# Exchange of the two PSUM banks among the A, R and U stages of the gated layer, with signal table and waits to match

A Trainium2 kernel in raw Bass, reviewed for correctness before it was run.

## The reference

~~~python
import numpy as np
import jax
import jax.numpy as jnp
def _softmax(x, axis=-1):
    return jax.nn.softmax(x, axis=axis)
def _gelu(x):
    return jax.nn.gelu(x, approximate=True)
def _silu(x):
    return jax.nn.silu(x)
def _sigmoid(x):
    return jax.nn.sigmoid(x)
def _layernorm(x, axis=-1, eps=1e-05):
    m = jnp.mean(x, axis=axis, keepdims=True)
    v = jnp.var(x, axis=axis, keepdims=True)
    return (x - m) / jnp.sqrt(v + eps)
def _scatter_add(tgt, idx, src, axis=0):
    return tgt.at[idx].add(src)
def _segment_sum(src, seg, n):
    return jax.ops.segment_sum(src, seg, n)
kernel_name = 'mk_adj_resnorm_d4_adj_r2_29c656'
def setup_inputs(seed: int=0):
    np.random.seed(seed)
    _w = jnp.asarray
    def _rec_inputs():
        import jax
        import jax.numpy as jnp
        _gk = jax.random.key(seed)
        x = -0.0002928 + 1 * jax.random.normal(jax.random.fold_in(_gk, 1), (16, 512, 128), jnp.float32)
        _w = (1.0 + jnp.arange(512, dtype=jnp.float32)) ** (-0.5)
        _w = _w / _w.mean()
        _pij = jnp.clip(0.0078125 * _w[:, None] * _w[None, :], 0.0, 1.0)
        _a = jax.random.uniform(jax.random.fold_in(_gk, 2), (512, 512)) < _pij
        _a = jnp.logical_or(_a, jnp.swapaxes(_a, -1, -2))
        _a = jnp.logical_or(_a, jnp.eye(512, dtype=bool))
        _af = _a.astype(jnp.float32)
        _af = _af * jax.random.uniform(jax.random.fold_in(_gk, 3), (512, 512), jnp.float32, 0.05, 1)
        adj = _af
        return (x, adj)
    x, adj = _rec_inputs()
    def _L0_gnn_setup():
        import jax, jax.numpy as jnp
        import numpy as np
        B, N, D = (32, 512, 128)
        TIME_STEP = 5
        key = jax.random.key(seed)
        ks = jax.random.split(key, 12)
        s2 = 1.0 / np.sqrt(2 * D)
        s1 = 1.0 / np.sqrt(D)
        return {'input': jax.random.normal(ks[0], (B, N, D), jnp.float32), 'in_matrix': jax.random.uniform(ks[1], (N, N), jnp.float32), 'out_matrix': jax.random.uniform(ks[2], (N, N), jnp.float32), 'w3_w': jax.random.normal(ks[3], (D, 2 * D), jnp.float32) * s2, 'w3_b': jnp.zeros((D,), jnp.float32), 'u3_w': jax.random.normal(ks[4], (D, D), jnp.float32) * s1, 'u3_b': jnp.zeros((D,), jnp.float32), 'w4_w': jax.random.normal(ks[5], (D, 2 * D), jnp.float32) * s2, 'w4_b': jnp.zeros((D,), jnp.float32), 'w5_w': jax.random.normal(ks[6], (D, 2 * D), jnp.float32) * s2, 'w5_b': jnp.zeros((D,), jnp.float32), 'u5_w': jax.random.normal(ks[7], (D, D), jnp.float32) * s1, 'u5_b': jnp.zeros((D,), jnp.float32), 'time_step': TIME_STEP}
    _L0_gnn_all = _L0_gnn_setup()
    _L0_gnn_in = {k: v for k, v in _L0_gnn_all.items() if k in ('w3_w', 'w3_b', 'u3_w', 'u3_b', 'w4_w', 'w4_b', 'w5_w', 'w5_b', 'u5_w', 'u5_b')}
    del _L0_gnn_all
    def _L1_gnn_setup():
        import jax, jax.numpy as jnp
        import numpy as np
        B, N, F_IN, F_OUT, ORDERS = (32, 1024, 128, 128, 2)
        NUM_MATRICES = 2 * ORDERS + 1
        def _cheb_hops(x0, A, orders):
            hops = []
            x1 = jnp.einsum('bnf,nw->bwf', x0, A)
            hops.append(x1)
            xk_1, xk_2 = (x1, x0)
            for _ in range(2, orders + 1):
                x2 = 2.0 * jnp.einsum('bnf,nw->bwf', xk_1, A) - xk_2
                hops.append(x2)
                xk_1, xk_2 = (x2, xk_1)
            return hops
        key = jax.random.key(seed)
        k1, k2, k3, k4, k5 = jax.random.split(key, 5)
        X = jax.random.normal(k1, (B, N, F_IN), dtype=jnp.float32)
        A1 = jax.random.uniform(k2, (N, N), dtype=jnp.float32) * (2.0 / N)
        A2 = jax.random.uniform(k3, (N, N), dtype=jnp.float32) * (2.0 / N)
        stdv = 1.0 / np.sqrt(F_OUT)
        Theta1 = jax.random.uniform(k4, (F_IN * NUM_MATRICES, F_OUT), dtype=jnp.float32, minval=-stdv, maxval=stdv)
        bias = jax.random.uniform(k5, (F_OUT,), dtype=jnp.float32, minval=-stdv, maxval=stdv)
        return {'X': X, 'A1': A1, 'A2': A2, 'Theta1': Theta1, 'bias': bias}
    _L1_gnn_all = _L1_gnn_setup()
    _L1_gnn_in = {k: v for k, v in _L1_gnn_all.items() if k in ('Theta1', 'bias')}
    del _L1_gnn_all
    def _L2_gnn_setup():
        import jax, jax.numpy as jnp
        import numpy as np
        B, N, D = (4, 4096, 128)
        key = jax.random.key(seed)
        kx, ka, kq, kk, kv = jax.random.split(key, 5)
        x = jax.random.normal(kx, (B, N, D), dtype=jnp.float32)
        mask = (jax.random.uniform(ka, (N, N)) < 0.05).astype(jnp.float32)
        A_shape = jnp.clip(mask + jnp.eye(N, dtype=jnp.float32), 0.0, 1.0)
        q = jax.random.normal(kq, (D, D), dtype=jnp.float32)
        k = jax.random.normal(kk, (D, D), dtype=jnp.float32)
        v = jax.random.normal(kv, (D, D), dtype=jnp.float32)
        return {'x': x, 'A_shape': A_shape, 'q': q, 'k': k, 'v': v}
    _L2_gnn_all = _L2_gnn_setup()
    _L2_gnn_in = {k: v for k, v in _L2_gnn_all.items() if k in ('q', 'k', 'v')}
    del _L2_gnn_all
    def _L3_gnn_setup():
        import jax, jax.numpy as jnp
        import numpy as np
        B, N, F_IN, F_OUT, K = (16, 1024, 128, 128, 3)
        def _scaled_laplacian(adj):
            n = adj.shape[0]
            A = adj * (1.0 - jnp.eye(n, dtype=adj.dtype))
            deg = A.sum(axis=1)
            safe = jnp.where(deg > 0, deg, 1.0)
            dinv = jnp.where(deg > 0, 1.0 / jnp.sqrt(safe), 0.0)
            return -(dinv[:, None] * A * dinv[None, :])
        key = jax.random.key(seed)
        k1, k2, k3, _ = jax.random.split(key, 4)
        x = jax.random.normal(k1, (B, N, F_IN), dtype=jnp.float32)
        adj = jax.random.uniform(k2, (N, N), dtype=jnp.float32)
        Ws = jax.random.normal(k3, (K, F_IN, F_OUT), dtype=jnp.float32) / np.float32(np.sqrt(F_IN))
        bias = jnp.zeros((F_OUT,), dtype=jnp.float32)
        return {'x': x, 'adj': adj, 'Ws': Ws, 'bias': bias}
    _L3_gnn_all = _L3_gnn_setup()
    _L3_gnn_in = {k: v for k, v in _L3_gnn_all.items() if k in ('Ws', 'bias')}
    del _L3_gnn_all
    return {'x': x, 'adj': adj, 'L0_gnn_w3_w': _L0_gnn_in['w3_w'], 'L0_gnn_w3_b': _L0_gnn_in['w3_b'], 'L0_gnn_u3_w': _L0_gnn_in['u3_w'], 'L0_gnn_u3_b': _L0_gnn_in['u3_b'], 'L0_gnn_w4_w': _L0_gnn_in['w4_w'], 'L0_gnn_w4_b': _L0_gnn_in['w4_b'], 'L0_gnn_w5_w': _L0_gnn_in['w5_w'], 'L0_gnn_w5_b': _L0_gnn_in['w5_b'], 'L0_gnn_u5_w': _L0_gnn_in['u5_w'], 'L0_gnn_u5_b': _L0_gnn_in['u5_b'], 'L1_gnn_Theta1': _L1_gnn_in['Theta1'], 'L1_gnn_bias': _L1_gnn_in['bias'], 'L2_gnn_q': _L2_gnn_in['q'], 'L2_gnn_k': _L2_gnn_in['k'], 'L2_gnn_v': _L2_gnn_in['v'], 'L3_gnn_Ws': _L3_gnn_in['Ws'], 'L3_gnn_bias': _L3_gnn_in['bias']}
def reference(x, adj, L0_gnn_w3_w, L0_gnn_w3_b, L0_gnn_u3_w, L0_gnn_u3_b, L0_gnn_w4_w, L0_gnn_w4_b, L0_gnn_w5_w, L0_gnn_w5_b, L0_gnn_u5_w, L0_gnn_u5_b, L1_gnn_Theta1, L1_gnn_bias, L2_gnn_q, L2_gnn_k, L2_gnn_v, L3_gnn_Ws, L3_gnn_bias):
    import jax
    import jax.numpy as jnp
    def _L0_gnn_ref(input, in_matrix, out_matrix, w3_w, w3_b, u3_w, u3_b, w4_w, w4_b, w5_w, w5_b, u5_w, u5_b, time_step):
        import jax, jax.numpy as jnp
        import numpy as np
        B, N, D = (32, 512, 128)
        TIME_STEP = 5
        def step(h, _):
            m_in = jnp.einsum('nm,bmd->bnd', in_matrix, h)
            m_out = jnp.einsum('nm,bmd->bnd', out_matrix, h)
            av = jnp.concatenate([m_in, m_out], axis=-1)
            u3 = h @ u3_w.T + u3_b
            z = jax.nn.sigmoid(av @ w3_w.T + w3_b + u3)
            r = jax.nn.sigmoid(av @ w4_w.T + w4_b + u3)
            hv = jnp.tanh(av @ w5_w.T + w5_b + (r * h @ u5_w.T + u5_b))
            h = (1.0 - z) * h + z * hv
            return (h, None)
        h, _ = jax.lax.scan(step, input, None, length=time_step)
        return h
    def _L1_gnn_ref(X, A1, A2, Theta1, bias):
        import jax, jax.numpy as jnp
        import numpy as np
        B, N, F_IN, F_OUT, ORDERS = (32, 1024, 128, 128, 2)
        NUM_MATRICES = 2 * ORDERS + 1
        def _cheb_hops(x0, A, orders):
            hops = []
            x1 = jnp.einsum('bnf,nw->bwf', x0, A)
            hops.append(x1)
            xk_1, xk_2 = (x1, x0)
            for _ in range(2, orders + 1):
                x2 = 2.0 * jnp.einsum('bnf,nw->bwf', xk_1, A) - xk_2
                hops.append(x2)
                xk_1, xk_2 = (x2, xk_1)
            return hops
        xs = [X] + _cheb_hops(X, A1, ORDERS) + _cheb_hops(X, A2, ORDERS)
        x = jnp.stack(xs, axis=2)
        b, n = (X.shape[0], X.shape[1])
        x = x.reshape(b, n, -1)
        out = jax.nn.relu(x @ Theta1 + bias)
        return out
    def _L2_gnn_ref(x, A_shape, q, k, v):
        import jax, jax.numpy as jnp
        import numpy as np
        B, N, D = (4, 4096, 128)
        input_dimension = x.shape[-1]
        Q = x @ q
        K = x @ k
        A = jnp.einsum('bnd,bmd->bnm', Q, K)
        A = A / jnp.sqrt(jnp.float32(input_dimension))
        A = jnp.tanh(A / 8.0) * 8.0
        A = jnp.exp(A) * A_shape
        A = A / jnp.sum(A, axis=-1, keepdims=True)
        out = A @ x @ v
        return out
    def _L3_gnn_ref(x, adj, Ws, bias):
        import jax, jax.numpy as jnp
        import numpy as np
        B, N, F_IN, F_OUT, K = (16, 1024, 128, 128, 3)
        def _scaled_laplacian(adj):
            n = adj.shape[0]
            A = adj * (1.0 - jnp.eye(n, dtype=adj.dtype))
            deg = A.sum(axis=1)
            safe = jnp.where(deg > 0, deg, 1.0)
            dinv = jnp.where(deg > 0, 1.0 / jnp.sqrt(safe), 0.0)
            return -(dinv[:, None] * A * dinv[None, :])
        L = _scaled_laplacian(adj)
        Tx0 = x
        out = jnp.einsum('bnf,fo->bno', Tx0, Ws[0])
        Tx1 = jnp.einsum('mn,bnf->bmf', L, Tx0)
        out = out + jnp.einsum('bnf,fo->bno', Tx1, Ws[1])
        for k in range(2, K):
            Tx2 = 2.0 * jnp.einsum('mn,bnf->bmf', L, Tx1) - Tx0
            out = out + jnp.einsum('bnf,fo->bno', Tx2, Ws[k])
            Tx0, Tx1 = (Tx1, Tx2)
        return out + bias
    x = _layernorm(x + _L0_gnn_ref(x, adj, adj, L0_gnn_w3_w, L0_gnn_w3_b, L0_gnn_u3_w, L0_gnn_u3_b, L0_gnn_w4_w, L0_gnn_w4_b, L0_gnn_w5_w, L0_gnn_w5_b, L0_gnn_u5_w, L0_gnn_u5_b, 5), axis=-1)
    x = _layernorm(x + _L1_gnn_ref(x, adj, adj, L1_gnn_Theta1, L1_gnn_bias), axis=-1)
    x = _layernorm(x + _L2_gnn_ref(x, adj, L2_gnn_q, L2_gnn_k, L2_gnn_v), axis=-1)
    x = _layernorm(x + _L3_gnn_ref(x, adj, L3_gnn_Ws, L3_gnn_bias), axis=-1)
    return x
_drawn_inputs = setup_inputs
def setup_inputs(seed=0):
    import zlib
    import numpy as np
    out = dict(_drawn_inputs(seed))
    spreads = {'L0_gnn_w3_b': (0.0, 0.1),
     'L0_gnn_u3_b': (0.0, 0.1),
     'L0_gnn_w4_b': (0.0, 0.356),
     'L0_gnn_w5_b': (0.0, 0.1),
     'L0_gnn_u5_b': (0.0, 0.1),
     'L3_gnn_bias': (0.0, 0.1)}
    factors = {'L1_gnn_bias': 2.961}
    for name, (base, spread) in spreads.items():
        noise = np.random.default_rng([zlib.crc32(name.encode()), seed]).standard_normal(out[name].shape)
        drawn = base * np.exp(spread * noise) if base else spread * noise
        out[name] = jnp.asarray(drawn.astype(out[name].dtype))
    for name, factor in factors.items():
        out[name] = (out[name] * factor).astype(out[name].dtype)
    return out
~~~

## The kernel before

This version failed with a data race:

~~~text
PsumBankConflict: PSUM bank conflict (core 0): PE WRITE(bank0_0) and the earlier DVE READ(bank0_0) both use PSUM bank 0, partitions 0-31, and nothing orders them: the earlier instruction is DVE instruction #104 and engine PE is only synchronized with DVE instructions through #103. Two engines may not access one 2048-byte PSUM bank within the same 32-partition quadrant at the same time, reads included and whether or not their bytes overlap (here partitions 0-127 on DVE and 0-127 on PE): the bank is one single-ported RAM per partition and the hardware does not arbitrate. On trn2 the NEFF runs to completion and NRT reports TRAINIUM_NC_ERROR_TYPE_PSUM_COLLISION (NRT_EXEC_COMPLETED_WITH_ERR, code 1004), a colliding read can return corrupted data and a colliding Activation or DVE write is mostly dropped; measured for every pairing of a PE write, an Activation read or write and a DVE read or write in one block, clean across quadrants and across banks. Order the two with a semaphore wait, or put them on different banks. (neuron-cc's scheduler fences such pairs, in a pass concourse does not run; Tile serializes the accesses to each PSUM bank.)
Prior Instruction I-2324 : DVE TensorTensor wait:S[n_hi_0]>=R[DVE_tmp_2321] out=[dt.float32r@n_lo0_set:[[512, 128], [1, 512]]] in=[dt.float32@bank0_0_set:[[512, 128], [1, 512]], dt.float32@n_hi0_set:[[512, 128], [1, 512]]] op=AluOpType.subtract  update:S[n_lo_0]++1
[cut]
~~~

~~~python
from contextlib import ExitStack
import concourse.bass as bass
from concourse import mybir
F32 = mybir.dt.float32
F32R = mybir.dt.float32r
ALU = mybir.AluOpType
ACT = mybir.ActivationFunctionType
AX_X = mybir.AxisListType.X
P = 128
LANES = 4
STEPS = 5
EPS = 1e-5
STAGES = [("X0", 0)]
for step in range(STEPS):
    STAGES += [("A", 0), ("R", 0), ("U", 0), ("T", 0) if step < STEPS - 1 else ("TL", 0)]
STAGES += [("XA", 1), ("Y", 1), ("YT", 1), ("Z", 1), ("ZT", 1)]
STAGES += [("X2", 2), ("G", 2), ("S", 0), ("S", 1), ("S", 2), ("S", 3), ("O", 2), ("V", 2), ("VT", 2)]
STAGES += [("XA", 3), ("Y", 3), ("YT", 3), ("Z", 3), ("ZT", 3)]
J = len(STAGES)
NORMS = [("TL", 0), ("ZT", 1), ("VT", 2), ("ZT", 3)]
GIVEN = {
    "bank0": ["X0", "A", "U", "T", "TL", "XA", "Y", "YT", "ZT", "X2", "S", "O", "VT"],
    "bank1": ["R", "U", "XA", "Z", "G", "O", "V"],
    "m_hi": ["A", "XA", "S", "O"],
    "t_hi": ["X0", "T", "XA", "X2"],
    "n_hi": ["X0", "T", "TL", "YT", ("ZT", 1), "VT"],
    "q_hi": ["R", "G"],
    "r_tanh": ["R", "S"],
    "s_exp": ["S"],
    "z_tanh": ["U"],
    "v_tanh": ["U"],
    "hT_copied": ["X0", "Y", "Z", "V"],
    "m_lo": ["A", "XA", "S", "O"],
    "t_lo": ["X0", "T", "XA", "X2"],
    "n_lo": ["X0", "T", "TL", "YT", ("ZT", 1), "VT"],
    "q_lo": ["R", "G"],
    "rh": ["R"],
    "v_minus_h": ["U"],
    "z_scaled": ["U"],
    "h_new": ["U"],
    "masked": ["S"],
    "recip": ["O"],
    "summed": NORMS,
    "stats": NORMS,
    "moments": NORMS,
    "normed": NORMS,
    "var_eps": NORMS,
    "rstd": NORMS,
    "e_sum": ["S"],
}
def given(signal, j):
    return sum(1 for s in STAGES[:max(j + 1, 0)] if s in GIVEN[signal] or s[0] in GIVEN[signal])
def back(slot, lane, lag):
    n = slot * LANES + lane - lag
    return n // LANES, n % LANES
class At:
    def __init__(self, j, g, i):
        self.j, self.g, self.i = j, g, i
    def upto(self, signal, j):
        n = given(signal, j) + self.g * given(signal, J - 1)
        if self.i is not None:
            n = n + self.i * (given(signal, 8) - given(signal, 4))
        return n
    def now(self, signal):
        return self.upto(signal, self.j)
    def before(self, signal):
        return self.upto(signal, self.j - 1)
def turns(first, last, g, i, lags, emit):
    for slot in range(first, last):
        for lane in range(LANES):
            for part in lags:
                s, k = back(slot, lane, part)
                if 0 <= s - k < J:
                    kind, layer = STAGES[s - k]
                    emit(kind, layer, part, k, At(s - k, g, i))
def schedule(engine, groups, lags, emit):
    with engine.Fori(0, groups) as g:
        turns(0, 5, g, None, lags, emit)
        with engine.Fori(0, STEPS - 2) as i:
            turns(5, 9, g, i, lags, emit)
        turns(5 + 4 * (STEPS - 2), J + LANES, g, None, lags, emit)
def resnorm_gnn(nc, x, adj, w3_w, w3_b, u3_w, u3_b, w4_w, w4_b, w5_w, w5_b, u5_w, u5_b,
                theta, bias1, q_w, k_w, v_w, ws, bias3, out):
    B, N, D = x.shape
    assert D == P and N % P == 0 and B % LANES == 0
    C = N // P
    GROUPS = B // LANES
    SCORE = 1.0 / (8.0 * float(D) ** 0.5)
    with ExitStack() as ctx:
        def sb(name, shape, dt=F32):
            return ctx.enter_context(nc.sbuf_tensor(name, shape, dt))
        def sem(name):
            return ctx.enter_context(nc.semaphore(name))
        def lanes(name, shape, dt=F32):
            return [sb(f"{name}{k}", shape, dt) for k in range(LANES)]
        At_f = sb("At_f", [P, C, N])
        adj_hi, adj_lo = sb("adj_hi", [P, C, N], F32R), sb("adj_lo", [P, C, N], F32R)
        adjT_hi, adjT_lo = sb("adjT_hi", [P, C, N], F32R), sb("adjT_lo", [P, C, N], F32R)
        lapT_hi, lapT_lo = sb("lapT_hi", [P, C, N], F32R), sb("lapT_lo", [P, C, N], F32R)
        ONES_W, W4, W34, W5, U3, U5H, T0, T1, T2, QK, VV, L0, L1, L2 = range(-1, 13)
        NW = 13
        w_hi, w_lo = sb("w_hi", [P, NW, P], F32R), sb("w_lo", [P, NW, P], F32R)
        ident = sb("ident", [P, P])
        ones = sb("ones", [P, P])
        cols = sb("cols", [P, 16])
        bias = sb("bias", [P, 4])
        BR, BZ, BV = range(3)
        neg_half = sb("neg_half", [P, C])
        eps = sb("eps", [P, C])
        zeros = sb("zeros", [P, N])
        deg = sb("deg", [P, 6, C])
        x_in = lanes("x_in", [P, C, P])
        x_nat = lanes("x_nat", [P, C, P])
        n_hi, n_lo = lanes("n_hi", [P, C, P], F32R), lanes("n_lo", [P, C, P], F32R)
        hT = lanes("hT", [P, N])
        t_hi, t_lo = lanes("t_hi", [P, N], F32R), lanes("t_lo", [P, N], F32R)
        m_hi, m_lo = lanes("m_hi", [P, N], F32R), lanes("m_lo", [P, N], F32R)
        q_hi, q_lo = lanes("q_hi", [P, N], F32R), lanes("q_lo", [P, N], F32R)
        r_buf, z_buf, v_buf = lanes("r_buf", [P, N]), lanes("z_buf", [P, N]), lanes("v_buf", [P, N])
        stats = lanes("stats", [P, C, 6])
        moments = lanes("moments", [P, C, 2])
        rstd = lanes("rstd", [P, 2, C])
        recip = lanes("recip", [P, C])
        bank0 = [ctx.enter_context(nc.psum_tensor(f"bank0_{k}", [P, N], F32)) for k in range(LANES)]
        bank1 = [ctx.enter_context(nc.psum_tensor(f"bank1_{k}", [P, N], F32)) for k in range(LANES)]
        sig = {s: [sem(f"{s}_{k}") for k in range(LANES)] for s in GIVEN}
        loaded = [sem(f"loaded_{k}") for k in range(LANES)]
        x_nat_free = [sem(f"x_nat_free_{k}") for k in range(LANES)]
        adj_loaded = sem("adj_loaded")
        w_loaded = sem("w_loaded")
        s_const = sem("s_const")
        s_ones = sem("s_ones")
        s_pe = sem("s_pe")
        s_dve = sem("s_dve")
        s_act = sem("s_act")
        s_pool = sem("s_pool")
        A_f = [r_buf[c] for c in range(C)]
        B_f = [z_buf[c] for c in range(C)]
        wraw = [x_nat[k] for k in range(LANES)]
        wsum = v_buf
        adj_rows = adj.rearrange("(c p) n -> p c n", p=P)
        x_rows = x.rearrange("b (c p) d -> b p c d", p=P)
        out_rows = out.rearrange("b (c p) d -> b p c d", p=P)
        block = ctx.enter_context(nc.Block())
        def raw(i):
            return wraw[i // C][:, i % C, :]
        R_W3A, R_W3B, R_W4A, R_W4B, R_W5A, R_W5B, R_U3, R_U5, R_Q, R_K = range(10)
        R_TH = 10
        ws_raw = hT[0]
        v_raw = hT[1]
        @block.sync
        def _(sp):
            for c in range(C):
                sp.dma_start(A_f[c][:], adj_rows[:, c, :]).then_inc(adj_loaded, 16)
            for dst, src in [(R_W3A, w3_w[:, 0:P]), (R_W3B, w3_w[:, P:2 * P]), (R_W4A, w4_w[:, 0:P]),
                             (R_W4B, w4_w[:, P:2 * P]), (R_W5A, w5_w[:, 0:P]), (R_W5B, w5_w[:, P:2 * P]),
                             (R_U3, u3_w), (R_U5, u5_w), (R_Q, q_w), (R_K, k_w)]:
                sp.dma_start(raw(dst), src).then_inc(w_loaded, 16)
            for t in range(5):
                sp.dma_start(raw(R_TH + t), theta[t * P:(t + 1) * P, :]).then_inc(w_loaded, 16)
            sp.dma_start(ws_raw[:, 0:3 * P].rearrange("p (k o) -> p k o", k=3),
                         ws.rearrange("k f o -> f k o")).then_inc(w_loaded, 16)
            sp.dma_start(v_raw[:, 0:P], v_w).then_inc(w_loaded, 16)
            for n, b in enumerate([w3_b, w4_b, w5_b, u3_b, u5_b, bias1, bias3]):
                sp.dma_start(cols[:, n:n + 1], b.rearrange("(p a) -> p a", a=1)).then_inc(w_loaded, 16)
            for k in range(LANES):
                sp.dma_start(x_in[k][:], x_rows[k]).then_inc(loaded[k], 16)
            with sp.Fori(0, GROUPS - 1) as g:
                for k in range(LANES):
                    sp.wait_ge(sig["summed"][k], g * len(NORMS) + 1)
                    src = x_rows[bass.ds(g * LANES + (k + LANES), 1)].rearrange("a p c d -> (a p) c d")
                    sp.dma_start(x_in[k][:], src).then_inc(loaded[k], 16)
                for k in range(LANES):
                    sp.wait_ge(sig["normed"][k], g * len(NORMS) + len(NORMS))
                    dst = out_rows[bass.ds(g * LANES + k, 1)].rearrange("a p c d -> (a p) c d")
                    sp.dma_start(dst, x_nat[k][:]).then_inc(x_nat_free[k], 16)
            for k in range(LANES):
                sp.wait_ge(sig["normed"][k], GROUPS * len(NORMS))
                sp.dma_start(out_rows[B - LANES + k], x_nat[k][:]).then_inc(x_nat_free[k], 16)
            for k in range(LANES):
                sp.wait_ge(x_nat_free[k], 16 * GROUPS + 1)
        W_ALL = 16 * (10 + 5 + 2 + 7)
        @block.tensor
        def _(pe):
            def three(dst, st_hi, st_lo, mv_hi, mv_lo, start, stop):
                pe.matmul(dst, st_hi, mv_hi, start=start, stop=False)
                pe.matmul(dst, st_hi, mv_lo, start=False, stop=False)
                return pe.matmul(dst, st_lo, mv_hi, start=False, stop=stop)
            pe.wait_ge(s_const, 1)
            pe.wait_ge(adj_loaded, 16 * C)
            for c in range(C):
                for r in range(C):
                    mm = pe.transpose(bank0[c][:, r * P:(r + 1) * P], A_f[r][:, c * P:(c + 1) * P], ident[:])
                mm.then_inc(s_pe, 1)
            pe.wait_ge(w_loaded, W_ALL)
            pe.wait_ge(s_dve, 2)
            for n, src in enumerate([wsum[0][:, 0:P], wsum[0][:, P:2 * P], wsum[0][:, 2 * P:3 * P], raw(R_U3)]):
                mm = pe.transpose(bank1[0][:, n * P:(n + 1) * P], src, ident[:])
            mm.then_inc(s_pe, 1)
            for n, src in enumerate([raw(R_U5), raw(R_Q), raw(R_K)]):
                mm = pe.transpose(bank1[1][:, n * P:(n + 1) * P], src, ident[:])
            mm.then_inc(s_pe, 1)
            pe.wait_ge(s_dve, 3)
            pe.matmul(bank1[2][:, 0:P], wsum[1][:, 0:P], wsum[1][:, P:2 * P], start=True, stop=True).then_inc(s_pe, 1)
            pe.wait_ge(s_dve, 4)
            pe.wait_ge(s_act, 1)
            for c in range(C):
                for r in range(C):
                    mm = pe.transpose(bank0[c][:, r * P:(r + 1) * P], B_f[r][:, c * P:(c + 1) * P], ident[:])
                mm.then_inc(s_pe, 1)
            pe.wait_ge(s_dve, 4 + C)
            pe.wait_ge(s_act, 2)
            def emit(kind, layer, part, k, at):
                def need(signal):
                    pe.wait_ge(sig[signal][k], at.before(signal))
                b0, b1 = bank0[k][:], bank1[k][:]
                def transposes(src):
                    for c in range(C):
                        mm = pe.transpose(bank0[k][:, c * P:(c + 1) * P], src(c), ident[:])
                    mm.then_inc(sig["bank0"][k], 1)
                def over_rows(dst, mv_hi, mv_lo, start):
                    need("n_hi")
                    for c in range(C):
                        pe.matmul(dst, n_hi[k][:, c, :], mv_hi[:, c, :], start=start and c == 0, stop=False)
                        pe.matmul(dst, n_hi[k][:, c, :], mv_lo[:, c, :], start=False, stop=False)
                    need("n_lo")
                    for c in range(C):
                        mm = pe.matmul(dst, n_lo[k][:, c, :], mv_hi[:, c, :], start=False, stop=(c == C - 1))
                    return mm
                def weight(dst, w, mv_hi, mv_lo, start, stop):
                    return three(dst, w_hi[:, w, :], w_lo[:, w, :], mv_hi[k][:], mv_lo[k][:], start, stop)
                if kind == "X0":
                    pe.wait_ge(loaded[k], at.g * 16 + 16)
                    transposes(lambda c: x_in[k][:, c, :])
                elif kind == "A":
                    if at.j == 1:
                        need("t_lo")
                    over_rows(b0, adjT_hi, adjT_lo, True).then_inc(sig["bank0"][k], 1)
                elif kind == "R":
                    need("t_hi")
                    need("t_lo")
                    weight(b1, U3, t_hi, t_lo, True, False)
                    need("m_hi")
                    need("m_lo")
                    weight(b1, W4, m_hi, m_lo, False, True).then_inc(sig["bank1"][k], 1)
                    weight(b0, W5, m_hi, m_lo, True, False)
                elif kind == "U":
                    need("r_tanh")
                    mm = pe.matmul(b1, w_hi[:, W34, :], m_hi[k][:], start=False, stop=False, skip_group_check=True)
                    pe.matmul(b1, w_hi[:, W34, :], m_lo[k][:], start=False, stop=False, skip_group_check=True)
                    mm = pe.matmul(b1, w_lo[:, W34, :], m_hi[k][:], start=False, stop=True, skip_group_check=True)
                    mm.then_inc(sig["bank1"][k], 1)
                    need("q_hi")
                    need("q_lo")
                    weight(b0, U5H, q_hi, q_lo, False, True).then_inc(sig["bank0"][k], 1)
                elif kind in ("T", "TL"):
                    need("h_new")
                    transposes(lambda c: hT[k][:, c * P:(c + 1) * P])
                elif kind == "XA":
                    mv_hi, mv_lo = (adj_hi, adj_lo) if layer == 1 else (lapT_hi, lapT_lo)
                    need("normed")
                    transposes(lambda c: x_nat[k][:, c, :])
                    over_rows(b1, mv_hi, mv_lo, True).then_inc(sig["bank1"][k], 1)
                elif kind == "Y":
                    need("t_hi")
                    need("t_lo")
                    weight(b0, T1 if layer == 1 else L1, t_hi, t_lo, True, False)
                    need("m_hi")
                    need("m_lo")
                    weight(b0, T2 if layer == 1 else L2, m_hi, m_lo, False, True).then_inc(sig["bank0"][k], 1)
                elif kind == "YT":
                    need("hT_copied")
                    transposes(lambda c: hT[k][:, c * P:(c + 1) * P])
                    weight(b1, T0 if layer == 1 else L0, t_hi, t_lo, True, False)
                elif kind == "Z":
                    mv_hi, mv_lo = (adj_hi, adj_lo) if layer == 1 else (lapT_hi, lapT_lo)
                    over_rows(b1, mv_hi, mv_lo, False).then_inc(sig["bank1"][k], 1)
                elif kind in ("ZT", "VT"):
                    need("hT_copied")
                    transposes(lambda c: hT[k][:, c * P:(c + 1) * P])
                elif kind == "X2":
                    need("normed")
                    transposes(lambda c: x_nat[k][:, c, :])
                elif kind == "G":
                    need("t_hi")
                    need("t_lo")
                    weight(b1, QK, t_hi, t_lo, True, True).then_inc(sig["bank1"][k], 1)
                if kind in ("S", "O"):
                    c = layer if kind == "S" else C
                    if c > 0:
                        need("m_hi")
                        if c == 1:
                            need("n_hi")
                            need("n_lo")
                        pe.matmul(b1, n_hi[k][:, c - 1, :], m_hi[k][:], start=(c == 1), stop=False)
                        pe.matmul(b1, n_lo[k][:, c - 1, :], m_hi[k][:], start=False, stop=False)
                        need("m_lo")
                        mm = pe.matmul(b1, n_hi[k][:, c - 1, :], m_lo[k][:], start=False, stop=(c == C))
                        if c == C:
                            mm.then_inc(sig["bank1"][k], 1)
                    if c < C:
                        if c == 0:
                            need("q_hi")
                            need("q_lo")
                        s = slice(c * P, (c + 1) * P)
                        three(b0, t_hi[k][:, s], t_lo[k][:, s], q_hi[k][:], q_lo[k][:], True, True)\
                            .then_inc(sig["bank0"][k], 1)
                    else:
                        need("e_sum")
                        for r in range(C):
                            mm = pe.matmul(bank0[k][:, 2 * r:2 * r + 2], v_buf[k][:, r * P:(r + 1) * P],
                                           ones[:, 0:2], start=True, stop=True)
                        mm.then_inc(sig["bank0"][k], 1)
                if kind == "V":
                    need("m_hi")
                    need("m_lo")
                    weight(b1, VV, m_hi, m_lo, True, True).then_inc(sig["bank1"][k], 1)
            schedule(pe, GROUPS, (0,), emit)
        @block.scalar
        def _(act):
            act.wait_ge(adj_loaded, 16 * C)
            for c in range(C):
                act.activation(adj_hi[:, c, :], A_f[c][:], ACT.Copy)
            for c in range(C):
                act.wait_ge(s_pe, c + 1)
                act.activation(At_f[:, c, :], bank0[c][:], ACT.Copy)
                mm = act.activation(adjT_hi[:, c, :], bank0[c][:], ACT.Copy)
            mm.then_inc(s_act, 1)
            act.wait_ge(s_dve, 4)
            for c in range(C):
                act.wait_ge(s_pe, 7 + c + 1)
                mm = act.activation(lapT_hi[:, c, :], bank0[c][:], ACT.Copy, scale=deg[:, 5, c:c + 1])
                mm.then_inc(s_pool, 1)
            act.wait_ge(s_dve, 4)
            act.activation(cols[:, 8:9], cols[:, 0:1], ACT.Exp).then_inc(s_act, 1)
            def emit(kind, layer, part, k, at):
                def wait(signal):
                    act.wait_ge(sig[signal][k], at.now(signal))
                def copy(signal, dst, src):
                    act.activation(dst, src, ACT.Copy).then_inc(sig[signal][k], 1)
                b0, b1 = bank0[k][:], bank1[k][:]
                key = (kind, part)
                if key == ("X0", 0):
                    act.wait_ge(loaded[k], at.g * 16 + 16)
                    copy("n_hi", n_hi[k][:], x_in[k][:])
                    wait("bank0")
                    copy("hT_copied", hT[k][:], b0)
                    copy("t_hi", t_hi[k][:], b0)
                elif key == ("A", 0):
                    wait("bank0")
                    copy("m_hi", m_hi[k][:], b0)
                elif key == ("R", 0):
                    wait("bank1")
                    act.activation(r_buf[k][:], b1, ACT.Tanh, bias=bias[:, BR:BR + 1], scale=0.5)\
                        .then_inc(sig["r_tanh"][k], 1)
                elif key == ("R", 1):
                    wait("rh")
                    copy("q_hi", q_hi[k][:], r_buf[k][:])
                elif key == ("U", 0):
                    wait("bank1")
                    act.activation(z_buf[k][:], b1, ACT.Tanh, bias=bias[:, BZ:BZ + 1], scale=0.5)\
                        .then_inc(sig["z_tanh"][k], 1)
                    wait("bank0")
                    act.activation(v_buf[k][:], b0, ACT.Tanh, bias=bias[:, BV:BV + 1]).then_inc(sig["v_tanh"][k], 1)
                elif key == ("T", 0):
                    wait("bank0")
                    copy("n_hi", n_hi[k][:], b0)
                    copy("t_hi", t_hi[k][:], hT[k][:])
                elif kind in ("TL", "ZT", "VT") and part == 2 and layer < 3:
                    wait("normed")
                    copy("n_hi", n_hi[k][:], x_nat[k][:])
                elif key == ("XA", 0):
                    wait("bank0")
                    copy("t_hi", t_hi[k][:], b0)
                    wait("bank1")
                    copy("m_hi", m_hi[k][:], b1)
                elif key == ("X2", 0):
                    wait("bank0")
                    copy("t_hi", t_hi[k][:], b0)
                elif key == ("Y", 0):
                    wait("bank0")
                    copy("hT_copied", hT[k][:], b0)
                elif key == ("YT", 0):
                    wait("bank0")
                    copy("n_hi", n_hi[k][:], b0)
                elif key == ("Z", 0):
                    wait("bank1")
                    act.activation(hT[k][:], b1, ACT.Relu if layer == 1 else ACT.Identity,
                                   bias=cols[:, 5:6] if layer == 1 else cols[:, 6:7])\
                        .then_inc(sig["hT_copied"][k], 1)
                elif key == ("G", 0):
                    wait("bank1")
                    copy("q_hi", q_hi[k][:], b1)
                elif key == ("S", 0):
                    wait("bank0")
                    act.activation(r_buf[k][:], b0, ACT.Tanh, scale=SCORE).then_inc(sig["r_tanh"][k], 1)
                    wait("r_tanh")
                    act.activation(r_buf[k][:], r_buf[k][:], ACT.Exp, scale=8.0).then_inc(sig["s_exp"][k], 1)
                elif key == ("S", 1):
                    wait("masked")
                    copy("m_hi", m_hi[k][:], r_buf[k][:])
                elif key == ("O", 0):
                    wait("bank1")
                    copy("m_hi", m_hi[k][:], b1)
                elif key == ("V", 0):
                    wait("bank1")
                    copy("hT_copied", hT[k][:], b1)
            schedule(act, GROUPS, (0, 1, 2), emit)
        @block.vector
        def _(dve):
            own = sem("own_dve")
            n_own = [0]
            def step(ins):
                n_own[0] += 1
                ins.then_inc(own, 1)
            def fence():
                dve.wait_ge(own, n_own[0])
            dve.memset(ones[:], 1.0).then_inc(s_ones, 1)
            dve.memset(eps[:], EPS)
            dve.memset(zeros[:], 0.0)
            dve.memset(neg_half[:], -0.5).then_inc(s_dve, 1)
            dve.wait_ge(w_loaded, W_ALL)
            step(dve.tensor_tensor(wsum[0][:, 0:P], raw(R_W4A), raw(R_W4B), ALU.add))
            step(dve.tensor_tensor(wsum[0][:, 3 * P:4 * P], raw(R_W3A), raw(R_W3B), ALU.add))
            fence()
            step(dve.tensor_tensor(wsum[0][:, P:2 * P], wsum[0][:, 3 * P:4 * P], wsum[0][:, 0:P], ALU.subtract))
            fence()
            dve.tensor_tensor(wsum[0][:, 2 * P:3 * P], raw(R_W5A), raw(R_W5B), ALU.add).then_inc(s_dve, 1)
            wf = [hT[2][:, 0:P], hT[2][:, P:2 * P], hT[2][:, 2 * P:3 * P], hT[2][:, 3 * P:4 * P],
                  hT[3][:, 0:P], hT[3][:, P:2 * P], hT[3][:, 2 * P:3 * P], hT[3][:, 3 * P:4 * P],
                  wsum[2][:, 0:P], wsum[2][:, P:2 * P], wsum[2][:, 2 * P:3 * P], wsum[2][:, 3 * P:4 * P],
                  wsum[3][:, 0:P]]
            tmp = wsum[3][:, P:2 * P]
            step(dve.tensor_tensor(tmp, raw(R_TH + 2), raw(R_TH + 4), ALU.add))
            fence()
            step(dve.tensor_tensor(wf[T0], raw(R_TH), tmp, ALU.subtract))
            step(dve.tensor_scalar(wf[T2], tmp, 2.0, None, ALU.mult))
            step(dve.tensor_tensor(wf[T1], raw(R_TH + 1), raw(R_TH + 3), ALU.add))
            step(dve.tensor_tensor(wf[L0], ws_raw[:, 0:P], ws_raw[:, 2 * P:3 * P], ALU.subtract))
            step(dve.tensor_copy(wf[L1], ws_raw[:, P:2 * P]))
            step(dve.tensor_scalar(wf[L2], ws_raw[:, 2 * P:3 * P], 2.0, None, ALU.mult))
            step(dve.tensor_copy(wf[VV], v_raw[:, 0:P]))
            step(dve.tensor_tensor(cols[:, 9:10], cols[:, 1:2], cols[:, 3:4], ALU.add))
            step(dve.tensor_tensor(cols[:, 10:11], cols[:, 0:1], cols[:, 3:4], ALU.add))
            step(dve.tensor_tensor(bias[:, BV:BV + 1], cols[:, 2:3], cols[:, 4:5], ALU.add))
            fence()
            step(dve.tensor_scalar(bias[:, BR:BR + 1], cols[:, 9:10], 0.5, None, ALU.mult))
            step(dve.tensor_scalar(bias[:, BZ:BZ + 1], cols[:, 10:11], 0.5, None, ALU.mult))
            dve.wait_ge(s_pe, C + 2)
            dve.tensor_copy(wsum[1][:, 0:2 * P], bank1[1][:, P:3 * P]).then_inc(s_dve, 1)
            for w, src in [(W4, bank1[0][:, 0:P]), (W34, bank1[0][:, P:2 * P]), (W5, bank1[0][:, 2 * P:3 * P]),
                           (U3, bank1[0][:, 3 * P:4 * P])]:
                step(dve.tensor_copy(wf[w], src))
            step(dve.tensor_scalar(wf[U5H], bank1[1][:, 0:P], 0.5, None, ALU.mult))
            dve.wait_ge(s_pe, C + 3)
            step(dve.tensor_copy(wf[QK], bank1[2][:, 0:P]))
            fence()
            for w in range(NW):
                step(dve.tensor_copy(w_hi[:, w, :], wf[w]))
            fence()
            for w in range(NW):
                step(dve.tensor_tensor(w_lo[:, w, :], wf[w], w_hi[:, w, :].bitcast(F32), ALU.subtract))
            dve.wait_ge(s_act, 1)
            for c in range(C):
                step(dve.tensor_tensor(adj_lo[:, c, :], A_f[c][:], adj_hi[:, c, :].bitcast(F32), ALU.subtract))
                step(dve.tensor_tensor(adjT_lo[:, c, :], At_f[:, c, :], adjT_hi[:, c, :].bitcast(F32), ALU.subtract))
            dve.wait_ge(s_const, 2)
            for c in range(C):
                step(dve.tensor_reduce(deg[:, 0, c:c + 1], B_f[c][:], AX_X, ALU.add))
            fence()
            step(dve.tensor_scalar(deg[:, 1, :], deg[:, 0, :], 0.0, None, ALU.is_gt))
            fence()
            step(dve.tensor_scalar(deg[:, 2, :], deg[:, 1, :], -1.0, 1.0, ALU.mult, ALU.add))
            step(dve.scalar_tensor_tensor(deg[:, 3, :], deg[:, 0, :], 0.0, deg[:, 1, :], ALU.max, ALU.mult))
            fence()
            dve.tensor_tensor(deg[:, 0, :], deg[:, 3, :], deg[:, 2, :], ALU.add).then_inc(s_ones, 1)
            dve.wait_ge(s_const, 3)
            step(dve.tensor_tensor(deg[:, 2, :], deg[:, 4, :], deg[:, 1, :], ALU.mult))
            fence()
            step(dve.tensor_scalar(deg[:, 5, :], deg[:, 2, :], -1.0, None, ALU.mult))
            for c in range(C):
                step(dve.tensor_scalar(B_f[c][:], B_f[c][:], deg[:, 2, c:c + 1], None, ALU.mult))
            fence()
            dve.tensor_copy(deg[:, 3, :], deg[:, 5, :]).then_inc(s_dve, 1)
            for c in range(C):
                dve.wait_ge(s_pool, c + 1)
                dve.scalar_tensor_tensor(lapT_lo[:, c, :], bank0[c][:], deg[:, 5, c:c + 1],
                                         lapT_hi[:, c, :].bitcast(F32), ALU.mult, ALU.subtract).then_inc(s_dve, 1)
            for k in range(LANES):
                dve.tensor_copy(recip[k][:, 0:1], deg[:, 5, 0:1]).then_inc(x_nat_free[k], 1)
            def emit(kind, layer, part, k, at):
                def wait(signal):
                    dve.wait_ge(sig[signal][k], at.now(signal))
                def low(signal, dst, src, hi):
                    dve.tensor_tensor(dst, src, hi.bitcast(F32), ALU.subtract).then_inc(sig[signal][k], 1)
                b0, b1 = bank0[k][:], bank1[k][:]
                key = (kind, part)
                if key == ("X0", 1):
                    wait("n_hi")
                    low("n_lo", n_lo[k][:], x_in[k][:], n_hi[k][:])
                    wait("t_hi")
                    low("t_lo", t_lo[k][:], b0, t_hi[k][:])
                elif key == ("A", 1):
                    wait("m_hi")
                    low("m_lo", m_lo[k][:], b0, m_hi[k][:])
                elif key == ("R", 1):
                    wait("r_tanh")
                    dve.scalar_tensor_tensor(r_buf[k][:], r_buf[k][:], 1.0, hT[k][:], ALU.add, ALU.mult)\
                        .then_inc(sig["rh"][k], 1)
                elif key == ("R", 2):
                    wait("q_hi")
                    low("q_lo", q_lo[k][:], r_buf[k][:], q_hi[k][:])
                elif key == ("U", 1):
                    wait("v_tanh")
                    dve.tensor_tensor(v_buf[k][:], v_buf[k][:], hT[k][:], ALU.subtract)\
                        .then_inc(sig["v_minus_h"][k], 1)
                    wait("v_minus_h")
                    dve.scalar_tensor_tensor(v_buf[k][:], z_buf[k][:], 1.0, v_buf[k][:], ALU.add, ALU.mult)\
                        .then_inc(sig["z_scaled"][k], 1)
                elif key == ("U", 2):
                    wait("z_scaled")
                    dve.scalar_tensor_tensor(hT[k][:], v_buf[k][:], 0.5, hT[k][:], ALU.mult, ALU.add)\
                        .then_inc(sig["h_new"][k], 1)
                elif key == ("T", 1):
                    wait("n_hi")
                    low("n_lo", n_lo[k][:], b0, n_hi[k][:])
                elif kind in ("TL", "ZT", "VT") and part == 1:
                    if kind == "TL":
                        dve.wait_ge(x_nat_free[k], at.g * 16 + 1)
                    wait("bank0")
                    if kind == "VT":
                        for c in range(C):
                            mm = dve.scalar_tensor_tensor(x_nat[k][:, c, :], bank0[k][:, c * P:(c + 1) * P],
                                                          recip[k][:, c:c + 1], x_nat[k][:, c, :],
                                                          ALU.mult, ALU.add)
                    else:
                        mm = dve.tensor_tensor(x_nat[k][:], b0.rearrange("p (c d) -> p c d", c=C),
                                               (x_in if kind == "TL" else x_nat)[k][:], ALU.add)
                    mm.then_inc(sig["summed"][k], 1)
                    wait("summed")
                    for c in range(C):
                        mm = dve.bn_stats(stats[k][:, c, :], x_nat[k][:, c, :])
                    mm.then_inc(sig["stats"][k], 1)
                    wait("stats")
                    dve.tensor_copy(recip[k][:, 0:1], stats[k][:, 0, 1:2])
                    for c in range(C):
                        mm = dve.bn_aggr(moments[k][:, c, :], stats[k][:, c, :])
                    mm.then_inc(sig["moments"][k], 1)
                elif kind in ("TL", "ZT", "VT") and part == 2:
                    wait("rstd")
                    for c in range(C):
                        mm = dve.tensor_scalar(x_nat[k][:, c, :], x_nat[k][:, c, :], moments[k][:, c, 0:1],
                                               rstd[k][:, 1, c:c + 1], ALU.subtract, ALU.mult)
                    mm.then_inc(sig["normed"][k], 1)
                elif kind in ("TL", "ZT", "VT") and part == 3 and layer < 3:
                    wait("n_hi")
                    low("n_lo", n_lo[k][:], x_nat[k][:], n_hi[k][:])
                elif key == ("XA", 1):
                    wait("t_hi")
                    low("t_lo", t_lo[k][:], b0, t_hi[k][:])
                    wait("m_hi")
                    low("m_lo", m_lo[k][:], b1, m_hi[k][:])
                elif key == ("X2", 1):
                    wait("t_hi")
                    low("t_lo", t_lo[k][:], b0, t_hi[k][:])
                elif key == ("YT", 1):
                    wait("n_hi")
                    low("n_lo", n_lo[k][:], b0, n_hi[k][:])
                elif key == ("G", 1):
                    wait("q_hi")
                    low("q_lo", q_lo[k][:], b1, q_hi[k][:])
                elif key == ("S", 1):
                    wait("s_exp")
                    dve.tensor_tensor(r_buf[k][:], r_buf[k][:], At_f[:, layer, :], ALU.mult)\
                        .then_inc(sig["masked"][k], 1)
                elif key == ("S", 2):
                    wait("m_hi")
                    low("m_lo", m_lo[k][:], r_buf[k][:], m_hi[k][:])
                elif key == ("O", 1):
                    wait("m_hi")
                    low("m_lo", m_lo[k][:], b1, m_hi[k][:])
                    wait("bank0")
                    dve.reciprocal(recip[k][:], bank0[k][:, 0:2 * C].rearrange("p (c t) -> p c t", t=2)[:, :, 0])\
                        .then_inc(sig["recip"][k], 1)
            schedule(dve, GROUPS, (0, 1, 2, 3), emit)
        @block.gpsimd
        def _(pool):
            pool.wait_ge(s_ones, 1)
            pool.affine_select(out=ident[:], in_=ones[:], compare_op=ALU.is_equal, fill=0.0, base=0,
                               pattern=[[-1, P]], channel_multiplier=1).then_inc(s_const, 1)
            pool.wait_ge(adj_loaded, 16 * C)
            for c in range(C):
                mm = pool.affine_select(out=B_f[c][:], in_=A_f[c][:], compare_op=ALU.not_equal, fill=0.0,
                                        base=c * P, pattern=[[-1, N]], channel_multiplier=1)
            mm.then_inc(s_const, 1)
            pool.wait_ge(s_dve, 1)
            pool.wait_ge(s_ones, 2)
            pool.tensor_tensor(deg[:, 4, :], deg[:, 0, :], neg_half[:], ALU.pow).then_inc(s_const, 1)
            def emit(kind, layer, part, k, at):
                def wait(signal):
                    pool.wait_ge(sig[signal][k], at.now(signal))
                key = (kind, part)
                if key == ("T", 0):
                    wait("t_hi")
                    pool.tensor_tensor(t_lo[k][:], hT[k][:], t_hi[k][:].bitcast(F32), ALU.subtract)\
                        .then_inc(sig["t_lo"][k], 1)
                elif kind in ("TL", "ZT", "VT") and part == 1:
                    wait("moments")
                    pool.tensor_tensor(rstd[k][:, 0, :], moments[k][:, :, 1], eps[:], ALU.add)\
                        .then_inc(sig["var_eps"][k], 1)
                    wait("var_eps")
                    pool.tensor_tensor(rstd[k][:, 1, :], rstd[k][:, 0, :], neg_half[:], ALU.pow)\
                        .then_inc(sig["rstd"][k], 1)
                elif key == ("S", 1):
                    wait("masked")
                    if layer == 0:
                        pool.tensor_tensor(v_buf[k][:], r_buf[k][:], zeros[:], ALU.add)\
                            .then_inc(sig["e_sum"][k], 1)
                    else:
                        pool.wait_ge(sig["e_sum"][k], at.before("e_sum"))
                        pool.tensor_tensor(v_buf[k][:], v_buf[k][:], r_buf[k][:], ALU.add)\
                            .then_inc(sig["e_sum"][k], 1)
            schedule(pool, GROUPS, (0, 1), emit)
_INS = ['x', 'adj', 'L0_gnn_w3_w', 'L0_gnn_w3_b', 'L0_gnn_u3_w', 'L0_gnn_u3_b', 'L0_gnn_w4_w', 'L0_gnn_w4_b',
        'L0_gnn_w5_w', 'L0_gnn_w5_b', 'L0_gnn_u5_w', 'L0_gnn_u5_b', 'L1_gnn_Theta1', 'L1_gnn_bias',
        'L2_gnn_q', 'L2_gnn_k', 'L2_gnn_v', 'L3_gnn_Ws', 'L3_gnn_bias']
def kernel(**inputs):
    import numpy as _np
    import concourse.bacc as _bacc
    from concourse import mybir as _mybir
    from concourse.bass_utils import run_bass_kernel_spmd as _run
    nc = _bacc.Bacc("TRN2", target_bir_lowering=False, num_devices=1)
    arrays, args = {}, []
    for name in _INS:
        a = _np.ascontiguousarray(inputs[name])
        arrays[f"in_{name}"] = a
        args.append(nc.dram_tensor(f"in_{name}", a.shape, _mybir.dt.from_np(a.dtype), kind="ExternalInput").ap())
    shape = _np.asarray(inputs['x']).shape
    args.append(nc.dram_tensor("out_0", shape, _mybir.dt.float32, kind="ExternalOutput").ap())
    resnorm_gnn(nc, *args)
    r = _run(nc, [arrays], core_ids=[0])
    return r.results[0]["out_0"]
~~~

## The change

Stage A's products move from `bank0` to `bank1`, so the adjacency matmuls of the next step can start as soon as `n_hi` is ready while VectorE still reads the transposes in `bank0` to form `n_lo`. The gate sums (U3, W4, then W34) move to `bank0`, and the candidate sum (W5, then U5H) moves to `bank1`. The `GIVEN` table, the ScalarE and VectorE reads and the semaphore names follow the move. The special `t_lo` wait in the first A is dropped because A no longer touches `bank0`.

~~~diff
--- before.py
+++ after.py
@@ -18,10 +18,10 @@
 STAGES += [("XA", 3), ("Y", 3), ("YT", 3), ("Z", 3), ("ZT", 3)]
 J = len(STAGES)
 NORMS = [("TL", 0), ("ZT", 1), ("VT", 2), ("ZT", 3)]
 GIVEN = {
-    "bank0": ["X0", "A", "U", "T", "TL", "XA", "Y", "YT", "ZT", "X2", "S", "O", "VT"],
-    "bank1": ["R", "U", "XA", "Z", "G", "O", "V"],
+    "bank0": ["X0", "R", "U", "T", "TL", "XA", "Y", "YT", "ZT", "X2", "S", "O", "VT"],
+    "bank1": ["A", "U", "XA", "Z", "G", "O", "V"],
     "m_hi": ["A", "XA", "S", "O"],
     "t_hi": ["X0", "T", "XA", "X2"],
     "n_hi": ["X0", "T", "TL", "YT", ("ZT", 1), "VT"],
     "q_hi": ["R", "G"],
@@ -232,28 +232,26 @@
                 if kind == "X0":
                     pe.wait_ge(loaded[k], at.g * 16 + 16)
                     transposes(lambda c: x_in[k][:, c, :])
                 elif kind == "A":
-                    if at.j == 1:
-                        need("t_lo")
-                    over_rows(b0, adjT_hi, adjT_lo, True).then_inc(sig["bank0"][k], 1)
+                    over_rows(b1, adjT_hi, adjT_lo, True).then_inc(sig["bank1"][k], 1)
                 elif kind == "R":
                     need("t_hi")
                     need("t_lo")
-                    weight(b1, U3, t_hi, t_lo, True, False)
+                    weight(b0, U3, t_hi, t_lo, True, False)
                     need("m_hi")
                     need("m_lo")
-                    weight(b1, W4, m_hi, m_lo, False, True).then_inc(sig["bank1"][k], 1)
-                    weight(b0, W5, m_hi, m_lo, True, False)
+                    weight(b0, W4, m_hi, m_lo, False, True).then_inc(sig["bank0"][k], 1)
+                    weight(b1, W5, m_hi, m_lo, True, False)
                 elif kind == "U":
                     need("r_tanh")
-                    mm = pe.matmul(b1, w_hi[:, W34, :], m_hi[k][:], start=False, stop=False, skip_group_check=True)
-                    pe.matmul(b1, w_hi[:, W34, :], m_lo[k][:], start=False, stop=False, skip_group_check=True)
-                    mm = pe.matmul(b1, w_lo[:, W34, :], m_hi[k][:], start=False, stop=True, skip_group_check=True)
-                    mm.then_inc(sig["bank1"][k], 1)
+                    pe.matmul(b0, w_hi[:, W34, :], m_hi[k][:], start=False, stop=False, skip_group_check=True)
+                    pe.matmul(b0, w_hi[:, W34, :], m_lo[k][:], start=False, stop=False, skip_group_check=True)
+                    pe.matmul(b0, w_lo[:, W34, :], m_hi[k][:], start=False, stop=True, skip_group_check=True)\
+                        .then_inc(sig["bank0"][k], 1)
                     need("q_hi")
                     need("q_lo")
-                    weight(b0, U5H, q_hi, q_lo, False, True).then_inc(sig["bank0"][k], 1)
+                    weight(b1, U5H, q_hi, q_lo, False, True).then_inc(sig["bank1"][k], 1)
                 elif kind in ("T", "TL"):
                     need("h_new")
                     transposes(lambda c: hT[k][:, c * P:(c + 1) * P])
                 elif kind == "XA":
@@ -346,23 +344,23 @@
                     wait("bank0")
                     copy("hT_copied", hT[k][:], b0)
                     copy("t_hi", t_hi[k][:], b0)
                 elif key == ("A", 0):
-                    wait("bank0")
-                    copy("m_hi", m_hi[k][:], b0)
+                    wait("bank1")
+                    copy("m_hi", m_hi[k][:], b1)
                 elif key == ("R", 0):
-                    wait("bank1")
-                    act.activation(r_buf[k][:], b1, ACT.Tanh, bias=bias[:, BR:BR + 1], scale=0.5)\
+                    wait("bank0")
+                    act.activation(r_buf[k][:], b0, ACT.Tanh, bias=bias[:, BR:BR + 1], scale=0.5)\
                         .then_inc(sig["r_tanh"][k], 1)
                 elif key == ("R", 1):
                     wait("rh")
                     copy("q_hi", q_hi[k][:], r_buf[k][:])
                 elif key == ("U", 0):
+                    wait("bank0")
+                    act.activation(z_buf[k][:], b0, ACT.Tanh, bias=bias[:, BZ:BZ + 1], scale=0.5)\
+                        .then_inc(sig["z_tanh"][k], 1)
                     wait("bank1")
-                    act.activation(z_buf[k][:], b1, ACT.Tanh, bias=bias[:, BZ:BZ + 1], scale=0.5)\
-                        .then_inc(sig["z_tanh"][k], 1)
-                    wait("bank0")
-                    act.activation(v_buf[k][:], b0, ACT.Tanh, bias=bias[:, BV:BV + 1]).then_inc(sig["v_tanh"][k], 1)
+                    act.activation(v_buf[k][:], b1, ACT.Tanh, bias=bias[:, BV:BV + 1]).then_inc(sig["v_tanh"][k], 1)
                 elif key == ("T", 0):
                     wait("bank0")
                     copy("n_hi", n_hi[k][:], b0)
                     copy("t_hi", t_hi[k][:], hT[k][:])
@@ -501,9 +499,9 @@
                     wait("t_hi")
                     low("t_lo", t_lo[k][:], b0, t_hi[k][:])
                 elif key == ("A", 1):
                     wait("m_hi")
-                    low("m_lo", m_lo[k][:], b0, m_hi[k][:])
+                    low("m_lo", m_lo[k][:], b1, m_hi[k][:])
                 elif key == ("R", 1):
                     wait("r_tanh")
                     dve.scalar_tensor_tensor(r_buf[k][:], r_buf[k][:], 1.0, hT[k][:], ALU.add, ALU.mult)\
                         .then_inc(sig["rh"][k], 1)
~~~

## The check

The check is the build for the chip, then a run in the instruction-level simulator with its race detector on. The run must end, and the outputs must be finite and agree with the reference within bounds. The ways it can end:

A. it passes
B. a data race: two accesses to the same memory (SBUF, PSUM or DRAM) that nothing orders, a PSUM bank conflict among them
C. a semaphore race: a wait that different increments can meet, or an increment or clear that is not ordered with a wait and can change what the wait sees
D. deadlock or hang: instructions wait on each other for ever, whether the build finds the cycle, the simulator stops, or the run times out
E. NaN or inf turns up in an output or on the way
F. wrong values: finite, but they differ from the reference by more than the check allows
G. a read of memory that was never written or still holds another tile's data, or an access out of bounds
H. the build refuses the kernel: no space, an operand or instruction that the hardware rules do not allow, or a check of the builder such as low-precision accumulation
I. the chip stops the program with an error

## The review, before the run

**Changed banks, per lane**
- A writes `b1`. Its last reader is the previous U's `v_tanh`. PE has that through `need("h_new")` in T, since DVE's U chain starts with `wait("v_tanh")`. At the first A of a later group, the reader is Z's Relu/Identity, covered by ZT's `need("hT_copied")`. Safe.
- DVE's `n_lo` read of `b0` now runs beside a PE write of `b1`. This closes the reported conflict.
- R writes U3 into `b0`. After X0, `need("t_lo")` orders DVE's read. After T, `over_rows` in A has already done `need("n_lo")`. Dropping the `at.j == 1` wait is sound.
- W5 overwrites `b1` only after `need("m_hi")` and `need("m_lo")`, the two readers of A's result. Safe.
- U adds W34 to `b0` after `need("r_tanh")`. U5H continues the group W5 opened in `b1`. Start flags are right: per the PSUM page of the Trainium skill, a write without the first flag adds where the bits are set, and nothing clears them in between.
- ACT's U reads `b0` then `b1`, in the order PE signals them.

**Counts.** `bank0` gets one increment each in X0, R, U, T. `bank1` gets one each in A and U. Both match `GIVEN`, and the loop term `given(8) - given(4)` gives 3 and 2 per step, as emitted. `t_lo` has two incrementing engines (DVE, Pool), but PE's R wait separates them.

**Deadlock.** PE at turn n needs only lane work from turn n-4, whose parts end by turn n-1. No cycle found.

**Later stages.** The earlier run stopped at lane 0's second A, so everything beyond it is unproven.
- XA, Y, YT, Z, ZT: each bank reuse follows a PE wait that covers the bank's readers. Safe.
- Norms: `summed`, `stats`, `moments`, `rstd` and `normed` form a complete chain.
- `recip` has no waiter. VT's write of `bank0` is still ordered after the reciprocal, because PE meanwhile waits on later DVE signals of other lanes (lane 1's `m_lo` at O for lane 0; lane 1's `n_lo` at XA for lane 3).

**Least trusted place: `r_buf` in the S stages.** Pool reads it for the row sums, for example `pool.tensor_tensor(v_buf[k][:], r_buf[k][:], zeros[:], ALU.add)`, and signals `e_sum`. Only Pool itself and PE at O (`need("e_sum")`) wait on that.

The next S stage on ACT does `wait("bank0")` and then overwrites: `act.activation(r_buf[k][:], b0, ACT.Tanh, scale=SCORE)`. PE's S1 before it needs `m_hi`, `n_hi`, `n_lo` and `m_lo`. These cover ACT's and DVE's reads of `r_buf`, but not Pool's.

An indirect path could still order them, so lane 0 needs numbers, with turn = 4·slot + lane:
- S0 is turn 112. Pool's sum runs at 113, DVE's `m_lo` at 114, and S1's tanh at 116.
- Pool's next signal that another engine waits on is lane 3's `rstd`. Its ZT is turn 115, so Pool emits it at 116 and DVE waits on it at 117. That is too late.
- The last Pool signal DVE had seen by turn 114 is lane 2's `rstd`, from Pool's turn 111, before the sum.

So ACT's write of `r_buf0` in S1 and Pool's read in S0 have no ordering. DVE's in-place mask multiply in S1 has the same gap. The quoted error is phrased in synchronised instruction counts, so the detector should object even if Pool would finish first in time. Lane 0 reaches this in group 0, before any output is compared.

**Numerics.** W34 = W3 − W4 turns r's sum into z's. The tanh forms of sigmoid and the Chebyshev folding agree with the reference. Exp's argument is at most 8. No NaN source was found.

Chances: A 5%, B 86%, C 3%, D 1%, E 1%, F 2%, G 1%, H 1%, I 0%.

Forecast: B

## The result

The version failed with a data race.

~~~text
RaceCondition: Single-core race (core 0)
WRITE(r_buf0) without proper synchronization with prior op READ(r_buf0) which is Pool instruction #42, but this WRITE is only synchronized with Pool instructions through #41.
Prior Instruction I-3133 :  PL TensorTensor wait:S[masked_0]>=R[Pool_tmp_3100] out=[dt.float32@v_buf0_set:[[512, 128], [1, 512]]] in=[dt.float32@r_buf0_set:[[512, 128], [1, 512]], dt.float32@zeros_set:[[512, 128], [1, 512]]] op=AluOpType.add  update:S[e_sum_0]++1
Current Instruction I-1953 : ACT Activation wait:S[bank0_0]>=R[Activation_tmp_1950] out=[dt.float32@r_buf0_set:[[512, 128], [1, 512]]] in=[dt.float32@bank0_0_set:[[512, 128], [1, 512]], 0, 0.011048543456039804, 0] func=ActivationFunctionType.Tanh  update:S[r_tanh_0]++1
~~~

## The repair

A later version passed the same check. Against the failing version:

~~~diff
--- before.py
+++ after.py
@@ -390,6 +390,8 @@
                     wait("bank1")
                     copy("q_hi", q_hi[k][:], b1)
                 elif key == ("S", 0):
+                    if layer > 0:
+                        act.wait_ge(sig["e_sum"][k], at.before("e_sum"))
                     wait("bank0")
                     act.activation(r_buf[k][:], b0, ACT.Tanh, scale=SCORE).then_inc(sig["r_tanh"][k], 1)
                     wait("r_tanh")
~~~

## Why

**The fault.** In lane 0's S stages, nothing makes ScalarE wait for the GpSimd read of `r_buf` before the next S stage overwrites that buffer.

GpSimd adds each masked score block into the row sums. For the first block it runs `pool.tensor_tensor(v_buf[k][:], r_buf[k][:], zeros[:], ALU.add)`, which increments `e_sum`. In the failing version only two places wait on `e_sum`: GpSimd itself in later S stages, and TensorE at O with `need("e_sum")`. O comes after all four S stages.

On ScalarE the next S stage begins with `wait("bank0")` and then writes `act.activation(r_buf[k][:], b0, ACT.Tanh, scale=SCORE)`. `bank0` comes from TensorE. Before its S1 scores, TensorE has waited for `m_hi`, `n_hi`, `n_lo` and `m_lo`. These cover ScalarE's copy out of `r_buf` and VectorE's subtraction from it. GpSimd is the third reader of the same data, and no wait covers it.

**The message, counted for lane 0 in the first group.** Stage j of lane k starts at turn 4j + 5k, and part p runs p turns later.
- S0 is stage 28, so it starts at turn 112. GpSimd's sum is part 1, at turn 113. VectorE's `m_lo` is part 2, at turn 114.
- S1 starts at turn 116, where ScalarE writes `r_buf0` again.
- Around these turns, the GpSimd signals that another engine waits on are the `rstd` ones. Lane 2's ZT starts at turn 110, so its `rstd` comes at turn 111, and VectorE waits for it at turn 112. VectorE's later `m_lo` carries that knowledge through TensorE to ScalarE.
- Lane 3's `rstd` comes at turn 116 and VectorE waits for it at turn 117, after the `m_lo` that S1 depends on.

So S1's Tanh is ordered behind lane 2's `rstd` and no further. In GpSimd's program, lane 2's `rstd` is the instruction directly before the sum. That fits the pair "Pool instruction #42" and "only synchronized with Pool instructions through #41". The prior instruction reads `zeros`, which only the first sum does. The current one is a Tanh with scale 0.011048543456039804, which is `SCORE` for D = 128.

The bank exchange did not cause this. The S lines are the same before and after it. The earlier version stopped at its PSUM conflict, before any report about the S stages.

**The repair.** `act.wait_ge(sig["e_sum"][k], at.before("e_sum"))` makes ScalarE wait for the sums of all earlier S stages. The value for S1 in the first group is 1, for S2 it is 2 and for S3 it is 3. Each later group adds 4.

The wait orders the Tanh and, by ScalarE's program order, the Exp. VectorE's in-place mask multiply waits on `s_exp`, so it is covered too. `layer > 0` leaves out S0, where the earlier sums belong to the previous group. TensorE's wait on `e_sum` at O already orders those.

This is a cure: it adds the missing ordering and changes neither data nor the checker. All added lines belong to it, and the passing run shows that nothing else was needed to pass this check.

**Not settled.** Only the first race is reported. By the code, lane 0's S1 to S2 and S2 to S3 had the same gap, as did the other lanes, except lane 3's S2 to S3: there the sum comes at turn 136, lane 0's VT `rstd` follows it in GpSimd's program at turn 137, and ScalarE waits for lane 0's `normed` at turn 138, before its Tanh at turn 139. No run shows reports for the other gaps. The tool's absolute Pool numbers were not reconstructed from the source; only the adjacency was matched.

## On a chip

It could do harm on a chip: if GpSimd ran late, the Tanh would overwrite scores still being summed, and the softmax denominators would be wrong with no error. This rests on the code and on the Trainium skill's page "Trainium Architecture — The Big Picture", which says engines run in parallel, ordered only by semaphores, and calls unsynchronised access to the same memory a real hazard. Whether the intervening work makes the overlap unlikely in practice was not run.

## The review in hindsight

The review was right in both letter and place. The deciding step was to list every reader of `r_buf` and compare the list with TensorE's waits: "These cover ACT's and DVE's reads of `r_buf`, but not Pool's." It then tested the one thing that could have saved the code, an indirect path through `rstd`, with turn numbers. It named lane 2's `rstd` as the last GpSimd signal known, which fits the tool's "#41" standing directly before "#42". It also saw that timing would not quiet the detector.

It added that VectorE's in-place mask multiply "has the same gap". That was true of the failing version, and the repair closes it through ScalarE's wait, since the multiply waits on `s_exp`.

Its judgement that the exchange of banks was sound is borne out: the passing version keeps the exchange unchanged and adds only the `e_sum` wait.

## What to carry to other kernels

When a buffer is reused, list every engine that reads it and find, for each reader, the wait that the next writer inherits; a chain that covers two readers says nothing about a third. An indirect ordering through another signal counts only if that signal is issued after the read and waited on before the write, so place both in program order with numbers. After a fix for a race, review the stages that the earlier run never reached, because the first report hides the later ones.
